# Layer-normalised block-masked linear times routed LoRA SiLU linear, plus residual

A Trainium2 kernel in Tile, and a series of changes to it. Each change is traced through the code, then its result is given.

The kernel normalises two batches of 1024 × 1024 activations and multiplies a block-masked linear by the SiLU of a linear whose weight is `worgT` plus a routed low-rank term, then adds the input. The float32 operands of both linears and of the low-rank product are split into two F32R parts, and TensorE accumulates three of the four part products in PSUM. Batch 0 runs as ordinary tiled products, while batch 1 is formed from 2 × 2 blocks with seven products per unit; its activations and its `y` weights are staged in the DRAM tiles `xv` and `yu`. `tc.manual_schedule` keeps TensorE, VectorE, ScalarE and GpSimd in code order, and slot releases and data dependencies become the semaphores between engines and DMAs. Several output and staging stores are collected in `late_stores` and issued on the ScalarE queue by `store_late`.

## The inputs

The reference program's inputs, by name, type and shape:

~~~text
L0_attn_data: float32 [2, 1024, 1024]
L0_attn_mask: int32 [1024, 1024]
L0_attn_weight: float32 [1024, 1024]
L0_attn_bias: float32 [1024]
L0_ffn_W_org: float32 [1024, 1024]
L0_ffn_lora_down: float32 [8, 1024, 64]
L0_ffn_lora_up: float32 [8, 64, 1024]
L0_ffn_lora_keys: float32 [8, 128]
L0_ffn_Wq: float32 [128, 1024]
~~~

## The kernel

This version passes the check below.

~~~python
import math
from contextlib import ExitStack
import concourse.bass as bass
import concourse.tile as tile
from concourse import mybir
from concourse._compat import with_exitstack
from concourse.masks import make_identity
F32 = mybir.dt.float32
F32R = mybir.dt.float32r
BF16 = mybir.dt.bfloat16
I32 = mybir.dt.int32
AF = mybir.ActivationFunctionType
ALU = mybir.AluOpType
AX = mybir.AxisListType
P = 128
B = 2
S = 1024
D = 1024
NKT = D // P
NH = 512
NQ = 256
TPB = S // P
E_, R_, KQ = 8, 64, 128
EPS = 1e-5
NWARM = 13
NWARM2 = 8
@with_exitstack
def kernel_body(
    ctx: ExitStack,
    tc: tile.TileContext,
    x: bass.AP,
    xT: bass.AP,
    mask: bass.AP,
    wT: bass.AP,
    bias: bass.AP,
    worgT: bass.AP,
    down: bass.AP,
    up: bass.AP,
    keysT: bass.AP,
    wq: bass.AP,
    wu: bass.AP,
    biasT: bass.AP,
    out: bass.AP,
):
    nc = tc.nc
    def open_pool(name, bufs=1, **kw):
        cm = tc.tile_pool(name=name, bufs=bufs, reuse_waits="tile", **kw)
        return cm, cm.__enter__()
    def close(*cms):
        for cm in cms:
            cm.__exit__(None, None, None)
    cpool = ctx.enter_context(tc.tile_pool(name="const", bufs=1))
    small = ctx.enter_context(tc.tile_pool(name="small", bufs=2))
    wpool = ctx.enter_context(tc.tile_pool(name="wslot", bufs=2))
    xpool = ctx.enter_context(tc.tile_pool(name="xg", bufs=2))
    natp = ctx.enter_context(tc.tile_pool(name="natf", bufs=1))
    dram = ctx.enter_context(tc.tile_pool(name="dram", bufs=1, space=bass.MemoryType.DRAM))
    late_cms = []
    for_late = lambda name, bufs: (late_cms.insert(0, open_pool(name, bufs)), late_cms[0][1])[1]
    c0pool = for_late("const0", 1)
    stash_p = for_late("stash", 8)
    stage_l = for_late("stage_l", 2)
    fold_cms = []
    for_fold = lambda name, bufs: (fold_cms.insert(0, open_pool(name, bufs, side="right")), fold_cms[0][1])[1]
    cupool = for_fold("cu", 5)
    stage = for_fold("stage", 2)
    ps_acc = ctx.enter_context(tc.tile_pool(name="ps_acc", bufs=4, space=bass.MemoryType.PSUM))
    ps_w = ctx.enter_context(tc.tile_pool(name="ps_w", bufs=2, space=bass.MemoryType.PSUM))
    ps_s = ctx.enter_context(tc.tile_pool(name="ps_s", bufs=2, space=bass.MemoryType.PSUM))
    ident = cpool.tile([P, P], F32, name="ident")
    make_identity(nc, ident)
    ones_r = c0pool.tile([P, P], F32R, name="ones_r")
    nc.vector.memset(ones_r.bitcast(F32), 1.0)
    inv_s = c0pool.tile([P, P], F32R, name="inv_s")
    nc.vector.memset(inv_s.bitcast(F32), 1.0 / S)
    mhalf = cpool.tile([P, 1], F32, name="mhalf")
    nc.vector.memset(mhalf, -0.5)
    ebase = cpool.tile([P, E_], F32, name="ebase")
    nc.vector.memset(ebase, math.e)
    misc = c0pool.tile([P, 3, NH], F32, name="misc")
    expand = misc[:, 0, :].bitcast(BF16)
    nc.vector.memset(expand, 1.0)
    ex4 = expand.rearrange("p (kb i) -> p kb i", i=32)
    nc.gpsimd.affine_select(
        out=ex4, in_=ex4, compare_op=ALU.is_ge, fill=0.0, base=0,
        pattern=[[-4, 32], [0, 32]], channel_multiplier=1,
    )
    nc.gpsimd.affine_select(
        out=ex4, in_=ex4, compare_op=ALU.is_ge, fill=0.0, base=3,
        pattern=[[4, 32], [0, 32]], channel_multiplier=-1,
    )
    pick4 = cpool.tile([P, 4], F32, name="pick4")
    nc.vector.tensor_reduce(pick4, ident.rearrange("p (a j) -> p j a", j=4), AX.X, ALU.add)
    keys_sb = c0pool.tile([P, E_], F32, name="keys_sb")
    bias_bc = c0pool.tile([P, D], F32, name="bias_bc")
    wq_sb = misc[:, 1:3, :].rearrange("p h n -> p (h n)")
    m_sb = cpool.tile([P, NKT, 32], F32, name="m_sb")
    rstd = cpool.tile([P, B * TPB], F32, name="rstd")
    bias_t = cpool.tile([P, NKT], F32, name="bias_t")
    xlate = [cupool.tile([P, D], F32, name="xlate", tag="cu") for _ in range(4)]
    acc = [cupool.tile([P, D], F32, name="acc0", tag="cu")]
    xg = {}
    means = {}
    raw = natp.tile([P, 7, 4, P], F32, name="raw")
    raw_flat = raw.rearrange("p a j n -> p (a j n)")
    turns = [0]
    def nat_tile(dt=F32):
        k = turns[0] % 3
        turns[0] += 1
        v = raw_flat[:, k * D : (k + 1) * D]
        return v if dt == F32 else v.bitcast(dt)
    stat = {}
    def bn(t, xn, h):
        if t not in stat:
            stat[t] = small.tile([P, 2, 6], F32, name="st", bufs=4)
        nc.vector.bn_stats(stat[t][:, h, :], xn[:, h * NH : (h + 1) * NH])
    def rstd_of(t):
        mv = small.tile([P, 2], F32, name="mv", bufs=10)
        nc.vector.bn_aggr(mv, stat[t])
        ve = small.tile([P, 1], F32, name="ve", bufs=3)
        nc.vector.tensor_scalar(ve, mv[:, 1:2], EPS, None, ALU.add)
        nc.gpsimd.tensor_tensor(rstd[:, t : t + 1], ve, mhalf, ALU.pow)
        means[t] = mv[:, 0:1]
    def shift_of(t):
        mr = small.tile([P, 1], F32, name="mr", bufs=3)
        nc.vector.tensor_scalar(mr, means[t], rstd[:, t : t + 1], -1.0, ALU.mult, ALU.mult)
        stat[t] = mr
    def norm(t, src, dst):
        nc.scalar.activation(dst, src, AF.Identity, bias=stat[t], scale=rstd[:, t : t + 1])
    def nat_stats(b, i):
        t = b * TPB + i
        xn = nat_tile()
        nc.sync.dma_start(xn, x[t * P : (t + 1) * P, :])
        bn(t, xn, 0)
        bn(t, xn, 1)
        rstd_of(t)
    def group(b, g):
        if (b, g) not in xg:
            xg[(b, g)] = xpool.tile([P, NKT, 2, NH], F32R, name="xgrp", tag="xg")
        return xg[(b, g)]
    turned = {}
    def turn(key, src_cols):
        pool, tag = ((ps_s, "ps_s"), (ps_w, "psw"))[len(turned) % 2]
        pt = pool.tile([P, 4, P], F32, name="pt", tag=tag)
        for k in range(4):
            nc.tensor.transpose(pt[:, k, :], src_cols(k), ident)
        turned[key] = pt
    mean_ps = {}
    staged = {}
    def spread_means(b, g):
        ps = ps_s.tile([P, 4, P], F32, name="mean_ps", tag="ps_s")
        for j in range(4):
            nc.tensor.transpose(ps[:, j, :], means[b * TPB + 4 * g + j].to_broadcast([P, P]), ident)
        ps = ps.rearrange("p j t -> p (j t)")
        mean_ps[(b, g)] = ps
    def xprep(b, g, kt):
        dst = group(b, g)
        t0 = b * S + g * NH
        st = stage.tile([P, NH], F32, name="xt", tag="st", bufs=6)
        nc.sync.dma_start(st, xT[kt * P : (kt + 1) * P, t0 : t0 + NH])
        nc.vector.tensor_tensor(st, st, mean_ps[(b, g)], ALU.subtract)
        nc.scalar.copy(dst[:, kt, 0, :], st)
        staged[("x", g, kt)] = st
    def xprep_lo(b, g, kt, eng=nc.vector):
        st = staged.pop(("x", g, kt))
        dst = group(b, g)
        eng.tensor_tensor(dst[:, kt, 1, :], st, dst[:, kt, 0, :].bitcast(F32), ALU.subtract)
    def xpreps(b, g, kts):
        for kt in kts:
            xprep(b, g, kt)
        for kt in kts:
            xprep_lo(b, g, kt)
    msum = {}
    spread = {}
    def mask_sum(qr, c, mt, eng, part=0):
        if qr not in msum:
            msum[qr] = small.tile([P, 2, 2], F32, name="s2")
        o = msum[qr][:, part, c : c + 1]
        if eng is nc.scalar:
            nc.scalar.activation(mt.bitcast(F32), mt, AF.Copy, accum_out=o)
        else:
            nc.vector.tensor_reduce(o, mt, AX.X, ALU.add)
    def mask_join(qr):
        m = msum[qr]
        nc.vector.tensor_tensor(m[:, 0, 1:2], m[:, 0, 1:2], m[:, 1, 1:2], ALU.add)
    def mask_spread(qr):
        r4 = small.tile([P, 2, 4], BF16, name="r4")
        nc.vector.scalar_tensor_tensor(
            r4, msum[qr][:, 0, :].unsqueeze(2).to_broadcast([P, 2, 4]), 0.0,
            pick4.unsqueeze(1).to_broadcast([P, 2, 4]), ALU.is_gt, ALU.mult,
        )
        spread[qr] = r4
    def mask_apply_mm(qr):
        r4 = spread[qr]
        mp = ps_s.tile([P, NKT, 8], F32, name="mp", tag="ps_s")
        for kt in range(NKT):
            nc.tensor.matmul(
                mp[:, kt, :], lhsT=expand[:, kt * P : (kt + 1) * P],
                rhs=r4.rearrange("p a b -> p (a b)"), start=True, stop=True,
            )
        spread[qr] = mp
    def mask_apply_cp(qr):
        nc.vector.tensor_copy(m_sb[:, :, 8 * qr : 8 * (qr + 1)], spread[qr])
    def mask_part(qr, c):
        mt = nat_tile(I32)
        nc.sync.dma_start(mt, mask[2 * qr + c])
        mask_sum(qr, c, mt, nc.scalar)
        if c == 1:
            mask_spread(qr)
            mask_apply_mm(qr)
            mask_apply_cp(qr)
    def new_slot():
        return wpool.tile([P, NKT, 2, NH], F32R, name="slot", tag="w")
    def s_mul(dst, h, kt):
        st = stage.tile([P, NH], F32, name="ws", tag="st", bufs=6)
        nc.sync.dma_start(st, wT[kt * P : (kt + 1) * P, h * NH : (h + 1) * NH])
        v = st.rearrange("p (b i) -> p b i", i=32)
        nc.vector.tensor_tensor(
            v, v, m_sb[:, kt, 16 * h : 16 * (h + 1)].unsqueeze(2).to_broadcast([P, 16, 32]), ALU.mult
        )
        nc.scalar.copy(dst[:, kt, 0, :], st)
        staged[("s", h, kt)] = st
    def s_lo(dst, h, kt):
        st = staged.pop(("s", h, kt))
        nc.vector.tensor_tensor(dst[:, kt, 1, :], st, dst[:, kt, 0, :].bitcast(F32), ALU.subtract)
    csel = {}
    def coeffs(b):
        def sums():
            xs = xsum
            rows = []
            for h in range(2):
                ps = ps_s.tile([P, 4, P], F32, name="xrow", tag="ps_s")
                for k in range(4):
                    nc.tensor.transpose(ps[:, k, :], xs[:, 4 * h + k : 4 * h + k + 1].to_broadcast([P, P]), ident)
                rows.append(ps.rearrange("p k i -> p (k i)"))
            csel[b] = rows
        def halves():
            hi = cupool.tile([P, 2, NH], F32R, name="mh", tag="cu")
            lo = cupool.tile([P, 2, NH], F32R, name="ml", tag="cu")
            for h in range(2):
                v = acc[b][:, h * NH : (h + 1) * NH]
                nc.scalar.copy(hi[:, h, :], v)
                nc.vector.tensor_tensor(lo[:, h, :], v, hi[:, h, :].bitcast(F32), ALU.subtract)
            csel[b] = hi, lo
        def query():
            qh = small.tile([P, 2], F32, name="qh")
            for h in range(2):
                if b == 0:
                    hi, lo = csel[b]
                    mp = ps_s.tile([P, NH], F32, name="mxp", tag="ps_s")
                    nc.tensor.matmul(mp, lhsT=inv_s, rhs=hi[:, h, :], start=True, stop=False)
                    nc.tensor.matmul(mp, lhsT=inv_s, rhs=lo[:, h, :], start=False, stop=True)
                else:
                    mp = csel[b][h]
                junk = stage_l.tile([P, NH], F32, name="junk", tag="g", bufs=2)
                nc.vector.scalar_tensor_tensor(
                    junk, mp, 1.0, wq_sb[:, h * NH : (h + 1) * NH], ALU.mult, ALU.mult, accum_out=qh[:, h : h + 1]
                )
            qb = small.tile([P, P], F32, name="qb", bufs=1)
            nc.vector.tensor_tensor(
                qb, qh[:, 0:1].to_broadcast([P, P]), qh[:, 1:2].to_broadcast([P, P]), ALU.add
            )
            csel[b] = qb
        def scores():
            sp = ps_s.tile([P, E_], F32, name="sp", tag="ps_s")
            nc.tensor.matmul(sp, lhsT=csel[b], rhs=keys_sb, start=True, stop=True)
            sc = small.tile([P, E_], F32, name="sc")
            nc.vector.tensor_scalar(sc, sp, (1.0 if b == 0 else 1.0 / S) / math.sqrt(KQ), None, ALU.mult)
            mx = small.tile([P, 1], F32, name="mx")
            nc.vector.tensor_reduce(mx, sc, AX.X, ALU.max)
            nc.vector.tensor_scalar(sc, sc, mx, None, ALU.subtract)
            ex = small.tile([P, E_], F32, name="ex")
            nc.gpsimd.tensor_tensor(ex, ebase, sc, ALU.pow)
            csel[b] = ex
        def soft():
            ex = csel[b]
            sm = small.tile([P, 1], F32, name="sm")
            nc.vector.tensor_reduce(sm, ex, AX.X, ALU.add)
            rs = small.tile([P, 1], F32, name="rs")
            nc.vector.reciprocal(rs, sm)
            c = small.tile([P, 4], F32, name="c")
            e2 = ex.rearrange("p (j two) -> p two j", two=2)
            for h in range(2):
                q = slice(64 * h, 64 * (h + 1))
                nc.vector.tensor_scalar(c[q, :], e2[q, h, :], rs[q, :], None, ALU.mult)
            csel[b] = c
        return (halves if b == 0 else sums), query, scores, soft
    cu = {}
    def scale_up(b, h):
        cu[(b, h)] = []
        for c in range(4):
            t = cupool.tile([P, 2, NH], F32R, name="cut", tag="cu")
            st = stage.tile([P, NH], F32, name="us", tag="st", bufs=6)
            nc.sync.dma_start(st, up[c * P : (c + 1) * P, h * NH : (h + 1) * NH])
            s = csel[b][:, c : c + 1]
            hi = t[:, 0, :]
            nc.scalar.activation(hi, st, AF.Copy, scale=s)
            nc.vector.scalar_tensor_tensor(
                t[:, 1, :], st, s, hi.bitcast(F32), ALU.mult, ALU.subtract
            )
            cu[(b, h)].append(t)
    def y_prep(b, h, kt):
        ds = stage.tile([P, 4, P], F32, name="ds", tag="st", bufs=6)
        nc.sync.dma_start(ds, down[kt])
        ws = stage.tile([P, NH], F32, name="wo", tag="st", bufs=6)
        nc.sync.dma_start(ws, worgT[kt * P : (kt + 1) * P, h * NH : (h + 1) * NH])
        dhi = stage.tile([P, 4, P], F32R, name="dhi", bufs=2)
        dlo = stage.tile([P, 4, P], F32R, name="dlo", bufs=2)
        nc.scalar.copy(dhi, ds)
        nc.vector.tensor_tensor(dlo, ds, dhi.bitcast(F32), ALU.subtract)
        staged[(b, h, kt)] = dhi, dlo, ws
    def y_mul(b, h, kt):
        dhi, dlo, ws = staged[(b, h, kt)]
        u = cu[(b, h)]
        ps = ps_w.tile([P, NH], F32, name="psw", tag="psw")
        for c in range(4):
            nc.tensor.matmul(ps, lhsT=dhi[:, c, :], rhs=u[c][:, 0, :], start=c == 0, stop=False)
            nc.tensor.matmul(ps, lhsT=dhi[:, c, :], rhs=u[c][:, 1, :], start=False, stop=False)
            nc.tensor.matmul(ps, lhsT=dlo[:, c, :], rhs=u[c][:, 0, :], start=False, stop=c == 3)
        staged[(b, h, kt)] = ps, ws
    def y_sum(b, h, kt):
        ps, ws = staged[(b, h, kt)]
        nc.vector.tensor_tensor(ws, ws, ps, ALU.add)
    def y_hi(dst, b, h, kt):
        nc.scalar.copy(dst[:, kt, 0, :], staged[(b, h, kt)][1])
    def y_add(dst, b, h, kt):
        y_sum(b, h, kt)
        y_hi(dst, b, h, kt)
    def y_lo(dst, b, h, kt):
        ps, ws = staged.pop((b, h, kt))
        nc.vector.tensor_tensor(dst[:, kt, 1, :], ws, dst[:, kt, 0, :].bitcast(F32), ALU.subtract)
    def y_fin(dst, b, h, kt):
        y_add(dst, b, h, kt)
        y_lo(dst, b, h, kt)
    stash = {}
    def open_gemm(b, i, w, c0=0, n=NH):
        ps = ps_acc.tile([P, NH], F32, name="acc_ps", tag="acc_ps")[:, :n]
        g, j = divmod(i, 4)
        xs = xg[(b, g)]
        cols = slice(j * P, (j + 1) * P)
        wc = slice(c0, c0 + n)
        def part(k0, k1):
            for kt in range(k0, k1):
                nc.tensor.matmul(ps, lhsT=xs[:, kt, 0, cols], rhs=w[:, kt, 0, wc], start=kt == 0, stop=False)
                nc.tensor.matmul(ps, lhsT=xs[:, kt, 0, cols], rhs=w[:, kt, 1, wc], start=False, stop=False)
                nc.tensor.matmul(ps, lhsT=xs[:, kt, 1, cols], rhs=w[:, kt, 0, wc], start=False, stop=kt == NKT - 1)
        return ps, part
    def gemm(b, i, w, c0=0, n=NH):
        ps, part = open_gemm(b, i, w, c0, n)
        part(0, NKT)
        return ps
    def s_evac(o, ps, b, i, c0, n):
        if b == 0 and i < 4:
            nc.vector.tensor_tensor(o, ps, bias_bc[:, c0 : c0 + n], ALU.add)
        else:
            t = b * TPB + i
            nc.vector.scalar_tensor_tensor(
                o, ps, rstd[:, t : t + 1], bias_bc[:, c0 : c0 + n], ALU.mult, ALU.add
            )
    def y_evac(o, ps, b, i):
        t = b * TPB + i
        nc.scalar.activation(o, ps, AF.Silu, scale=1.0 if t < 4 else rstd[:, t : t + 1])
    def quarter_evac(i, qr, ps):
        if qr == 0:
            stash[(0, 0, i)] = stash_p.tile([P, NH], F32, name="stash", tag="stash")
        c0 = qr * NQ
        s_evac(stash[(0, 0, i)][:, c0 : c0 + NQ], ps, 0, i, c0, NQ)
    def tile_evac(kind, b, h, i, ps):
        mine = stash_p.tile([P, NH], F32, name="stash", tag="stash")
        if kind == "s":
            s_evac(mine, ps, b, i, h * NH, NH)
        else:
            y_evac(mine, ps, b, i)
        stash[(b, h, i)] = mine
    def final_evac(kind, b, h, i, ps, res):
        t = b * TPB + i
        mine = stage_l.tile([P, NH], F32, name="mine", tag="g", bufs=2)
        if kind == "s":
            s_evac(mine, ps, b, i, h * NH, NH)
        else:
            y_evac(mine, ps, b, i)
        nc.vector.tensor_tensor(mine, mine, stash[(b, h, i)], ALU.mult)
        nc.vector.tensor_tensor(res, res, mine, ALU.add)
        late_stores.append((out[t * P : (t + 1) * P, h * NH : (h + 1) * NH], res))
    late_stores = []
    def store_late():
        while late_stores:
            nc.scalar.dma_start(*late_stores.pop(0))
    pending = []
    def flush():
        while pending:
            pending.pop(0)()
    def phase(kind, b, h, w, final, jobs):
        for i in range(TPB):
            t = b * TPB + i
            if final:
                res = stage_l.tile([P, NH], F32, name="res", tag="res", bufs=3)
                nc.sync.dma_start(res, x[t * P : (t + 1) * P, h * NH : (h + 1) * NH])
            flush()
            ps = gemm(b, i, w)
            if final:
                pending.append(J(final_evac, kind, b, h, i, ps, res))
            else:
                pending.append(J(tile_evac, kind, b, h, i, ps))
            for job in jobs(i):
                job()
    J = lambda f, *a: (lambda: f(*a))
    s0 = new_slot()
    ramp = wpool.tile([P, 4, 2, D], F32, name="ramp", tag="w")
    mh = [ramp[:, q, :, :].bitcast(I32) for q in range(2)]
    wh = [ramp[:, 2 + q, :, :].rearrange("p a (k n) -> p (a k) n", n=NQ) for q in range(2)]
    xr = [acc[0]] + [nat_tile() for _ in range(3)]
    xr += xlate
    g0 = group(0, 0)
    sums = {}
    squares = {}
    def x_load(i, parts=1):
        n = D // parts
        for h in range(parts):
            nc.sync.dma_start(xr[i][:, h * n : (h + 1) * n], x[i * P : (i + 1) * P, h * n : (h + 1) * n])
    def mask_load(q):
        for c in range(2):
            nc.sync.dma_start(mh[q][:, c, :], mask[2 * q + c])
    def w_load(q, k0):
        nc.sync.dma_start(
            wh[q][:, k0 : k0 + 4, :],
            wT[k0 * P : (k0 + 4) * P, q * NQ : (q + 1) * NQ].rearrange("(k p) n -> p k n", p=P),
        )
    def w_mul(q, k0, eng, n=2):
        v = wh[q][:, k0 : k0 + n, :].rearrange("p k (b i) -> p k b i", i=32)
        eng.tensor_tensor(
            v, v, m_sb[:, k0 : k0 + n, 8 * q : 8 * (q + 1)].unsqueeze(3).to_broadcast([P, n, 8, 32]), ALU.mult
        )
    def w_hi(q, k0, n=2):
        nc.scalar.copy(s0[:, k0 : k0 + n, 0, q * NQ : (q + 1) * NQ], wh[q][:, k0 : k0 + n, :])
    def w_lo(q, k0, eng=nc.vector, n=2):
        c = slice(q * NQ, (q + 1) * NQ)
        eng.tensor_tensor(
            s0[:, k0 : k0 + n, 1, c], wh[q][:, k0 : k0 + n, :], s0[:, k0 : k0 + n, 0, c].bitcast(F32), ALU.subtract
        )
    def x_turn(i, h):
        turn((i, h), lambda k: xr[i][:, (4 * h + k) * P : (4 * h + k + 1) * P])
    def x_hi(i, h):
        nc.scalar.copy(g0[:, 4 * h : 4 * h + 4, 0, i * P : (i + 1) * P], turned[(i, h)])
    def x_lo(i, h):
        c = slice(i * P, (i + 1) * P)
        nc.vector.tensor_tensor(
            g0[:, 4 * h : 4 * h + 4, 1, c], turned[(i, h)], g0[:, 4 * h : 4 * h + 4, 0, c].bitcast(F32), ALU.subtract
        )
    def x_stats(i, h):
        bn(i, xr[i], h)
    def mean_sum(i):
        sums[i] = small.tile([P, 1], F32, name="sum")
        nc.scalar.activation(xr[i], xr[i], AF.Copy, accum_out=sums[i])
    def mean_of(i):
        m = small.tile([P, 1], F32, name="mean")
        nc.vector.tensor_scalar(m, sums[i], 1.0 / D, None, ALU.mult)
        means[i] = m
    def square_sum(i, h):
        if h == 0:
            squares[i] = small.tile([P, 4], F32, name="sq")
            neg = small.tile([P, 1], F32, name="neg")
            nc.vector.tensor_scalar(neg, means[i], -1.0, None, ALU.mult)
            stat[i] = neg
        junk = stage_l.tile([P, NH], F32, name="junk", tag="g", bufs=2)
        for q in range(2):
            c = slice(h * NH + q * NQ, h * NH + (q + 1) * NQ)
            nc.scalar.activation(
                junk[:, :NQ], xr[i][:, c], AF.Square, bias=stat[i], accum_out=squares[i][:, 2 * h + q : 2 * h + q + 1]
            )
    def rstd_from(i):
        ve = small.tile([P, 1], F32, name="ve", bufs=3)
        nc.vector.tensor_reduce(ve, squares[i], AX.X, ALU.add)
        nc.vector.tensor_scalar(ve, ve, 1.0 / D, EPS, ALU.mult, ALU.add)
        nc.gpsimd.tensor_tensor(rstd[:, i : i + 1], ve, mhalf, ALU.pow)
    def x_norm(i):
        norm(i, xr[i], xr[i])
    def x_norm_half(i, h):
        v = xr[i][:, h * NH : (h + 1) * NH]
        norm(i, v, v)
    def add_acc(i, eng, h=None):
        c = slice(0, D) if h is None else slice(h * NH, (h + 1) * NH)
        eng.tensor_tensor(acc[0][:, c], acc[0][:, c], xr[i][:, c], ALU.add)
    with tc.manual_schedule(engines={mybir.EngineType.PE, mybir.EngineType.DVE, mybir.EngineType.Activation, mybir.EngineType.Pool}):
        x_load(0, 2)
        x_load(1)
        mask_load(0)
        w_load(0, 0)
        w_load(0, 4)
        x_load(2)
        mask_load(1)
        x_load(3)
        w_load(1, 0)
        w_load(1, 4)
        nc.sync.dma_start(bias_bc, bias.partition_broadcast(P))
        for i in range(4, 8):
            x_load(i)
        nc.sync.dma_start(wq_sb, wq)
        nc.sync.dma_start(keys_sb, keysT)
        nc.sync.dma_start(bias_t, biasT)
        warm = ps_acc.tile([P, 4, P], F32, name="warm", tag="acc_ps")
        def warm_up(n):
            for _ in range(n):
                nc.tensor.matmul(
                    warm, lhsT=ones_r, rhs=ones_r.unsqueeze(1).to_broadcast([P, 4, P]), start=True, stop=True
                )
        warm_up(NWARM)
        x_stats(0, 0)
        x_stats(0, 1)
        rstd_of(0)
        shift_of(0)
        x_norm_half(0, 0)
        x_norm_half(0, 1)
        x_turn(0, 0)
        x_turn(0, 1)
        warm_up(NWARM2)
        x_stats(1, 0)
        x_stats(1, 1)
        rstd_of(1)
        mask_sum(0, 0, mh[0][:, 0, :], nc.vector)
        x_hi(0, 0)
        mask_sum(0, 1, mh[0][:, 1, NH:], nc.scalar, 1)
        mask_sum(0, 1, mh[0][:, 1, :NH], nc.vector)
        mask_join(0)
        mask_spread(0)
        shift_of(1)
        mask_apply_mm(0)
        warm_up(2)
        mask_apply_cp(0)
        x_hi(0, 1)
        x_norm_half(1, 0)
        w_mul(0, 0, nc.vector, 1)
        w_mul(0, 1, nc.vector, 1)
        w_mul(0, 2, nc.gpsimd)
        x_lo(0, 0)
        x_turn(1, 0)
        warm_up(4)
        w_hi(0, 0, 1)
        w_hi(0, 1, 1)
        w_lo(0, 0, nc.vector, 1)
        w_lo(0, 1, nc.vector, 1)
        w_hi(0, 2)
        p0, t0 = open_gemm(0, 0, s0, 0, NQ)
        p1, t1 = open_gemm(0, 1, s0, 0, NQ)
        t0(0, 2)
        w_lo(0, 2)
        t0(2, 4)
        x_hi(1, 0)
        x_lo(1, 0)
        w_mul(0, 4, nc.gpsimd)
        w_mul(0, 6, nc.gpsimd)
        w_hi(0, 4)
        x_norm_half(1, 1)
        w_hi(0, 6)
        w_lo(0, 4, nc.gpsimd)
        w_lo(0, 6, nc.gpsimd)
        t1(0, 2)
        x_turn(1, 1)
        t1(2, 4)
        x_lo(0, 1)
        x_hi(1, 1)
        x_stats(2, 0)
        x_stats(2, 1)
        rstd_of(2)
        mask_sum(1, 0, mh[1][:, 0, :], nc.scalar)
        t0(4, 8)
        x_lo(1, 1)
        shift_of(2)
        add_acc(1, nc.gpsimd)
        x_norm_half(2, 0)
        x_norm_half(2, 1)
        x_stats(3, 0)
        x_stats(3, 1)
        t1(4, 7)
        x_turn(2, 0)
        t1(7, 8)
        x_hi(2, 0)
        x_turn(2, 1)
        rstd_of(3)
        x_lo(2, 0)
        x_hi(2, 1)
        shift_of(3)
        add_acc(2, nc.gpsimd)
        x_norm_half(3, 0)
        x_norm_half(3, 1)
        x_lo(2, 1)
        mask_sum(1, 1, mh[1][:, 1, :], nc.vector)
        mask_spread(1)
        p2, t2 = open_gemm(0, 2, s0, 0, NQ)
        t2(0, 4)
        x_turn(3, 0)
        t2(4, 6)
        x_hi(3, 0)
        mask_apply_mm(1)
        t2(6, 8)
        x_turn(3, 1)
        x_lo(3, 0)
        x_hi(3, 1)
        mask_apply_cp(1)
        for k0 in range(0, 8, 2):
            w_mul(1, k0, nc.vector if k0 < 4 else nc.gpsimd)
        x_lo(3, 1)
        p3, t3 = open_gemm(0, 3, s0, 0, NQ)
        t3(0, 8)
        for k0 in range(0, 8, 2):
            w_hi(1, k0)
        mean_sum(6)
        mean_sum(7)
        w_lo(1, 0)
        quarter_evac(0, 0, p0)
        w_lo(1, 2)
        w_lo(1, 4, nc.gpsimd)
        w_lo(1, 6, nc.gpsimd)
        x_stats(4, 0)
        x_stats(4, 1)
        x_stats(5, 0)
        rstd_of(4)
        quarter_evac(1, 0, p1)
        x_stats(5, 1)
        q0, u0 = open_gemm(0, 0, s0, NQ, NQ)
        u0(0, 8)
        shift_of(4)
        x_norm(4)
        rstd_of(5)
        mean_of(6)
        mean_of(7)
        q1, u1 = open_gemm(0, 1, s0, NQ, NQ)
        u1(0, 3)
        spread_means(0, 1)
        u1(3, 8)
        add_acc(3, nc.gpsimd)
        quarter_evac(2, 0, p2)
        shift_of(5)
        xprep(0, 1, 0)
        xprep(0, 1, 1)
        x_norm(5)
        xprep_lo(0, 1, 0)
        quarter_evac(3, 0, p3)
        q2, u2 = open_gemm(0, 2, s0, NQ, NQ)
        u2(0, 8)
        q3, u3 = open_gemm(0, 3, s0, NQ, NQ)
        u3(0, 8)
        for kt in range(2, 6):
            xprep(0, 1, kt)
            xprep_lo(0, 1, kt - 1, nc.gpsimd if kt == 4 else nc.vector)
            if kt == 4:
                quarter_evac(0, 1, q0)
            square_sum(6 + (kt - 2) // 2, kt % 2)
        xprep(0, 1, 6)
        xprep_lo(0, 1, 5, nc.gpsimd)
        xprep(0, 1, 7)
        xprep_lo(0, 1, 6)
        xprep_lo(0, 1, 7)
        quarter_evac(1, 1, q1)
        rstd_from(6)
        rstd_from(7)
        q4, u4 = open_gemm(0, 4, s0)
        u4(0, 8)
        shift_of(6)
        shift_of(7)
        x_norm(6)
        x_norm(7)
        add_acc(4, nc.vector)
        quarter_evac(2, 1, q2)
        add_acc(5, nc.vector)
        quarter_evac(3, 1, q3)
        add_acc(6, nc.vector)
        for h in range(2):
            add_acc(7, nc.vector, h)
        halves, query, scores, soft = coeffs(0)
        halves()
        y00 = new_slot()
        q5, u5 = open_gemm(0, 5, s0)
        u5(0, 8)
        q6, u6 = open_gemm(0, 6, s0)
        u6(0, 4)
        query()
        tile_evac("s", 0, 0, 4, q4)
        y_prep(0, 0, 0)
        u6(4, 7)
        scores()
        tile_evac("s", 0, 0, 5, q5)
        soft()
        scale_up(0, 0)
        y_prep(0, 0, 1)
        u6(7, 8)
        tile_evac("s", 0, 0, 6, q6)
        q7, u7 = open_gemm(0, 7, s0)
        u7(0, 8)
        for k in range(NKT):
            y_mul(0, 0, k)
            if k == 0:
                tile_evac("s", 0, 0, 7, q7)
            y_sum(0, 0, k)
            if k + 2 < NKT:
                y_prep(0, 0, k + 2)
            y_hi(y00, 0, 0, k)
            y_lo(y00, 0, 0, k)
        def mix_jobs(dst, b, h, i):
            if i == 0:
                y_prep(b, h, 0)
            if i + 1 < NKT:
                y_prep(b, h, i + 1)
            y_mul(b, h, i)
            if i + 1 < NKT:
                pending.insert(0, J(y_add, dst, b, h, i))
                pending.append(J(y_lo, dst, b, h, i))
            else:
                pending.insert(0, J(y_fin, dst, b, h, i))
        y01 = new_slot()
        def jobs_b(i):
            if i == 0:
                yield J(scale_up, 0, 1)
            yield J(mix_jobs, y01, 0, 1, i)
            yield J(store_late)
            if i < 4:
                yield J(mask_part, 2 + i // 2, i % 2)
            for t in ((0,), (1, 2), (3, 4), (5,), (6, 7), (), (), ())[i]:
                yield J(nat_stats, 1, t)
            if i == 4:
                yield J(wide_load, 0, 0)
                yield J(wide_load, 0, 1)
            if i == 5:
                yield J(spread_stats)
                yield J(wide_a, 0)
            if i == 6:
                yield J(wide_b, 0)
            if i == 7:
                yield J(wide_load, 1, 0)
                yield J(wide_load, 1, 1)
        xv = dram.tile([4, P, 7, NH], F32, name="xv")
        yu = dram.tile([4, P, 4, 4, P], F32, name="yu")
        xsum = small.tile([P, NKT], F32, name="xsum", bufs=1)
        rows = {}
        def spread_stats():
            for what, col in (("mean", lambda t: means[t]), ("rstd", lambda t: rstd[:, t : t + 1])):
                rows[what] = nat_tile().rearrange("p (g n) -> p g n", g=2)
                for g in range(2):
                    ps = ps_s.tile([P, 4, P], F32, name="row_ps", tag="ps_s")
                    for j in range(4):
                        nc.tensor.transpose(ps[:, j, :], col(TPB + 4 * g + j).to_broadcast([P, P]), ident)
                    nc.scalar.copy(rows[what][:, g, :], ps.rearrange("p j t -> p (j t)"))
        wide = {}
        def wide_load(j, half):
            if half == 0:
                pair = lambda n: cupool.tile([P, 2, NH], F32, name=n, tag="cu")
                if j == 0:
                    tt = [stash_p.tile([P, NH], F32, name="tt", tag="stash") for _ in range(2)]
                    wide[0] = pair("ac"), tt, nat_tile().rearrange("p (g n) -> p g n", g=2)
                elif j == 1:
                    ac, bd, tt = pair("ac"), pair("bd"), pair("tt")
                    wide[1] = ac, [tt[:, 0], tt[:, 1]], bd
                elif j == 2:
                    tt = pair("tt")
                    wide[2] = wide[0][0], [tt[:, 0], tt[:, 1]], wide[0][2]
                else:
                    wide[3] = wide[1]
            kt = j + 4 * half
            t = wide[j][2 * half]
            nc.sync.dma_start(t.rearrange("p g n -> p (g n)"), xT[kt * P : (kt + 1) * P, S : 2 * S])
        def wide_norm(j, half):
            t = wide[j][2 * half]
            nc.vector.tensor_tensor(t, t, rows["mean"], ALU.subtract)
            nc.vector.scalar_tensor_tensor(
                t, t, 1.0, rows["rstd"], ALU.mult, ALU.mult, accum_out=xsum[:, j + 4 * half : j + 4 * half + 1]
            )
        def sub(o, a, b):
            nc.vector.tensor_tensor(o, a, b, ALU.subtract)
        def fresh():
            return stage.tile([P, NH], F32, name="xt", tag="st", bufs=6)
        def wide_a(j):
            wide_norm(j, 0)
        def wide_b(j):
            wide_norm(j, 1)
            ac, (t1, t2), bd = wide[j]
            sub(t1, ac[:, 1], ac[:, 0])
            sub(t2, bd[:, 1], t1)
            sub(ac[:, 1], bd[:, 1], ac[:, 1])
            t4 = stash_p.tile([P, NH], F32, name="t4", tag="stash") if j == 0 else fresh()
            sub(t4, bd[:, 0], t2)
            late_stores.append((xv[j, :, 0:2, :], ac))
            late_stores.append((xv[j, :, 2:4, :], bd))
            for k, t in ((4, t1), (5, t2), (6, t4)):
                late_stores.append((xv[j, :, k, :], t))
        phase("y", 0, 0, y00, True, jobs_b)
        s1 = new_slot()
        steps = coeffs(1)
        def jobs_c(i):
            yield J(s_mul, s1, 1, i)
            yield J(store_late)
            yield J(s_lo, s1, 1, i)
            if i in (1, 3):
                yield J(wide_load, (i + 3) // 2, 0)
                yield J(wide_load, (i + 3) // 2, 1)
            if i < 6:
                yield J((wide_a, wide_b)[i % 2], 1 + i // 2)
            if i == 6:
                yield steps[0]
                yield steps[1]
            if i == 7:
                yield steps[2]
                yield steps[3]
                yield J(scale_up, 1, 0)
        phase("y", 0, 1, y01, False, jobs_c)
        folds = [(h, kt) for h in range(2) for kt in range(NKT)]
        def fold(n):
            h, kt = folds[n]
            if n + 1 < len(folds):
                y_prep(1, *folds[n + 1])
            store_late()
            y_mul(1, h, kt)
            flush()
            y_sum(1, h, kt)
            ps, ws = staged.pop((1, h, kt))
            late_stores.append((
                yu[:, :, 2 * h + kt // 4, kt % 4, :].rearrange("u p n -> p u n"),
                ws.rearrange("p (u n) -> p u n", n=P),
            ))
            if n == NKT - 1:
                scale_up(1, 1)
        xw = {}
        XV = (0, 2, 3, 4, 5, 1, 6)
        def fill(j, m, pool=None):
            if j not in xw:
                home, tag = ((wpool, "w"), (xpool, "xg"), (xpool, "xg"), (wpool, "w"))[j]
                xw[j] = home.tile([P, 7, 2, NH], F32R, name="xw", tag=tag)
            if pool is None:
                st = misc[:, len(spare) % 3, :]
                spare.append(m)
            else:
                st = pool.tile([P, NH], F32, name="xs")
            nc.sync.dma_start(st, xv[j, :, XV[m], :])
            nc.scalar.copy(xw[j][:, m, 0, :], st)
            nc.vector.tensor_tensor(xw[j][:, m, 1, :], st, xw[j][:, m, 0, :].bitcast(F32), ALU.subtract)
        spare = []
        ORDER_X = (0, 3, 4, 1, 5, 2, 6)
        def s_tile(i):
            res = stage_l.tile([P, NH], F32, name="res", tag="res", bufs=3)
            nc.sync.dma_start(res, x[i * P : (i + 1) * P, NH:])
            store_late()
            flush()
            ps = gemm(0, i, s1)
            pending.append(J(final_evac, "s", 0, 1, i, ps, res))
        units = [("s", 0), ("y", 0), ("y", 1), ("s", 1), ("y", 2), ("s", 2), ("y", 3), ("s", 3)]
        opools = [None, None]
        ow = {}
        def unit_load(u, i):
            kind, p = units[u]
            src = wu[p] if kind == "s" else yu[p].rearrange("p a j n -> p (a j n)")
            c = slice(2 * i * NH, 2 * (i + 1) * NH)
            nc.sync.dma_start(raw_flat[:, c], src[:, c])
        def unit_mask(u, i):
            kind, p = units[u]
            if kind == "y":
                return
            v = raw[:, 2 * i : 2 * i + 2].rearrange("p a j (b n) -> p (a j) b n", n=32)
            c0 = 4 * (p + 4 * i)
            nc.vector.tensor_tensor(
                v, v, m_sb[:, :, c0 : c0 + 4].unsqueeze(3).to_broadcast([P, NKT, 4, 32]), ALU.mult
            )
        def unit_sum(i):
            o, a, b, op = (
                (4, 2, 3, ALU.add), (5, 4, 0, ALU.subtract), (6, 1, 5, ALU.subtract), (2, 0, 2, ALU.subtract)
            )[i]
            nc.vector.tensor_tensor(raw[:, o], raw[:, a], raw[:, b], op)
        def unit_split(u, a, b):
            if u not in ow:
                ow[u] = opools[u % 2].tile([P, 7, 2, 4, P], F32R, name="ow")
            o = ow[u]
            nc.scalar.copy(o[:, a:b, 0], raw[:, a:b])
            nc.vector.tensor_tensor(o[:, a:b, 1], raw[:, a:b], o[:, a:b, 0].bitcast(F32), ALU.subtract)
        def unit_jobs(u):
            if u >= len(units):
                return [[] for _ in range(7)]
            ahead = [J(unit_load, u + 1, i) for i in range(2)] if u + 1 < len(units) else []
            return [
                [],
                [J(unit_mask, u, 0), J(unit_mask, u, 1)],
                [J(unit_sum, i) for i in range(4)],
                [J(unit_split, u, 0, 2)],
                [J(unit_split, u, 4, 6)],
                [J(unit_split, u, 2, 4)] + ahead,
                [J(unit_split, u, 6, 7)],
            ]
        for_unit0 = unit_jobs(0)
        early = for_unit0[1] + for_unit0[2]
        y_prep(1, *folds[0])
        done = 0
        filled = [0, 0]
        def fills(j, n):
            for _ in range(n):
                fill(j, ORDER_X[filled[j]])
                filled[j] += 1
        for i, n in enumerate((4, 4, 3, 3, 2)):
            s_tile(i)
            for k in range(n):
                fold(done)
                done += 1
                if i < 3 and (i == 2 or k in (1, 3)):
                    fills(0, 1)
                if i > 2 and (i == 4 or k):
                    fills(1, 1)
                if i in (2, 3):
                    early.pop(0)()
            if i == 0:
                unit_load(0, 0)
                unit_load(0, 1)
        fills(1, 1)
        store_late()
        close(*[cm for cm, _ in fold_cms])
        cm_o0, opools[0] = open_pool("o0", 1, side="right")
        cm_xs, xs_pool = open_pool("xs", 4, side="right")
        for k in (3, 4, 5, 6):
            for job in for_unit0[k]:
                job()
        s_tile(5)
        for k in range(2):
            fill(1, ORDER_X[5 + k], xs_pool)
        s_tile(6)
        s_tile(7)
        gates = {}
        held = {}
        pools_b1 = {}
        def out_tile(u, i, t, ps):
            kind, p = units[u]
            n = p + 4 * i
            bias = bias_t[:, n : n + 1]
            if u % 2 == 0:
                g = pools_b1["gate"].tile([P, NH], F32, name="gate")
                if kind == "s":
                    nc.scalar.activation(g, ps, AF.Identity, bias=bias)
                else:
                    nc.scalar.activation(g, ps, AF.Silu)
                gates[(p, i, t)] = g
                return
            g = gates.pop((p, i, t))
            res = held.pop((i, t))
            if kind == "s":
                nc.vector.scalar_tensor_tensor(g, ps, bias, g, ALU.add, ALU.mult)
            else:
                y = pools_b1["tmp"].tile([P, NH], F32, name="yt", tag="yt", bufs=1)
                nc.scalar.activation(y, ps, AF.Silu)
                nc.vector.tensor_tensor(g, g, y, ALU.mult)
            nc.vector.tensor_tensor(res, res, g, ALU.add)
            nc.sync.dma_start(out[S + n * P : S + (n + 1) * P, t * NH : (t + 1) * NH], res)
        def res_load(u, i, t):
            if u % 2 == 1:
                n = units[u][1] + 4 * i
                res = pools_b1["tmp"].tile([P, NH], F32, name="rest", tag="rest", bufs=3)
                nc.sync.dma_start(res, xT[n * P : (n + 1) * P, S + t * NH : S + (t + 1) * NH])
                held[(i, t)] = res
        def product(u, a, m, ps, start, js=range(4)):
            o = ow[u]
            for j in js:
                for k, (wl, xl) in enumerate(((0, 0), (0, 1), (1, 0))):
                    nc.tensor.matmul(
                        ps, lhsT=o[:, a, wl, j, :], rhs=xw[j][:, m, xl, :],
                        start=start and j == 0 and k == 0, stop=j == 3 and k == 2, skip_group_check=True,
                    )
        def snap(ps, tag):
            t = pools_b1["tmp2"].tile([P, NH], F32, name=tag, tag=tag, bufs=1)
            nc.scalar.copy(t, ps)
            return t
        def quad(u, ahead, behind=()):
            def after(k):
                for job in behind[k : k + 1]:
                    for f in job:
                        f()
            def slot(k):
                for job in ahead[k]:
                    job()
            pa = ps_acc.tile([P, NH], F32, name="acc_ps", tag="acc_ps")
            if u == 0:
                py = ps_s.tile([P, NH], F32, name="py", tag="ps_s")
                product(u, 0, 0, pa, True, (0, 1))
                product(u, 4, 3, py, True, (0, 1))
                product(u, 0, 0, pa, True, (2, 3))
            else:
                product(u, 0, 0, pa, True)
            after(0)
            pb = ps_acc.tile([P, NH], F32, name="acc_ps", tag="acc_ps")
            nc.scalar.copy(pb, pa)
            slot(0)
            if u == 0:
                product(u, 4, 3, py, True, (2, 3))
            else:
                py = ps_s.tile([P, NH], F32, name="py", tag="ps_s")
                product(u, 4, 3, py, True)
            after(1)
            s5 = snap(py, "s5")
            res_load(u, 0, 0)
            slot(1)
            product(u, 5, 4, pb, False)
            after(2)
            s2 = snap(pb, "s2")
            nc.vector.tensor_tensor(py, py, s2, ALU.add)
            res_load(u, 0, 1)
            slot(2)
            product(u, 1, 1, pa, False)
            after(3)
            out_tile(u, 0, 0, pa)
            res_load(u, 1, 1)
            slot(3)
            product(u, 2, 5, pb, False)
            after(4)
            nc.scalar.copy(pa, pb)
            nc.vector.tensor_tensor(pb, pb, s5, ALU.add)
            slot(4)
            product(u, 6, 2, py, False)
            out_tile(u, 0, 1, py)
            out_tile(u, 1, 1, pb)
            res_load(u, 1, 0)
            slot(5)
            product(u, 3, 6, pa, False)
            out_tile(u, 1, 0, pa)
            slot(6)
        for m in ORDER_X[:2]:
            for j in (2, 3):
                fill(j, m, xs_pool)
        flush()
        close(*[cm for cm, _ in late_cms])
        cm_o1, opools[1] = open_pool("o1", 1)
        cm_g, pools_b1["gate"] = open_pool("gate", 4)
        cm_t2, pools_b1["tmp2"] = open_pool("tmp2", 1)
        ahead = unit_jobs(1)
        behind = [[J(fill, j, m, xs_pool) for j in (2, 3)] for m in ORDER_X[2:]]
        behind[1].insert(0, store_late)
        quad(0, ahead, behind)
        close(cm_xs)
        cm_t, pools_b1["tmp"] = open_pool("tmp", 1, side="right")
        for u in range(1, len(units)):
            quad(u, unit_jobs(u + 1))
        close(cm_t, cm_o0, cm_t2, cm_g, cm_o1)
_ORDER = ["x", "xT", "mask", "wT", "bias", "worgT", "down", "up", "keysT", "wq", "wu", "biasT"]
def _layout(inputs):
    import numpy as np
    a = {k: np.asarray(v) for k, v in inputs.items()}
    x = a["L0_attn_data"].reshape(B * S, D)
    mask = a["L0_attn_mask"].reshape(8, 4, 32, 32, 32).transpose(0, 3, 1, 2, 4).reshape(8, P, D)
    down = (
        a["L0_ffn_lora_down"].transpose(0, 2, 1).reshape(4, P, NKT, P).transpose(2, 1, 0, 3)
    )
    return {
        "x": x,
        "xT": x.T,
        "mask": mask,
        "wT": a["L0_attn_weight"].T,
        "bias": a["L0_attn_bias"],
        "worgT": a["L0_ffn_W_org"].T,
        "down": down,
        "up": a["L0_ffn_lora_up"].reshape(E_ * R_, D),
        "keysT": a["L0_ffn_lora_keys"].T,
        "wq": a["L0_ffn_Wq"],
        "wu": a["L0_attn_weight"].T.reshape(2, 4, P, 2, 4, P).transpose(4, 2, 3, 0, 1, 5).reshape(4, P, 16 * P),
        "biasT": a["L0_attn_bias"].reshape(NKT, P).T,
    }
def kernel(**inputs):
    import numpy as np
    import concourse.bacc as bacc
    from concourse.bass_utils import run_bass_kernel_spmd
    nc = bacc.Bacc("TRN2", target_bir_lowering=False, num_devices=1, dynamic_dma_scratch_size=SCRATCH)
    arrays, args = {}, []
    laid = _layout(inputs)
    for name in _ORDER:
        v = np.ascontiguousarray(laid[name])
        arrays[f"in_{name}_dram"] = v
        args.append(
            nc.dram_tensor(f"in_{name}_dram", v.shape, mybir.dt.from_np(v.dtype), kind="ExternalInput").ap()
        )
    args.append(nc.dram_tensor("out_0_dram", (B * S, D), F32, kind="ExternalOutput").ap())
    with tile.TileContext(nc, schedule_with_timeline_sim=True) as tc:
        kernel_body(tc, *args)
    r = run_bass_kernel_spmd(nc, [arrays], core_ids=[0])
    o = r.results[0]["out_0_dram"].reshape(B, S, D)
    return np.stack([o[0], o[1].T])
SCRATCH = 1024
~~~

## The check

Each version is built for the chip and then run in the instruction-level simulator with its race detector on. The run must end, and the outputs must be finite and agree with the reference within bounds. A version can fail by a data race (a PSUM bank conflict among them), a semaphore race, a deadlock, NaN or inf, wrong values, a read of memory that it has not written, or a refusal by the build. The simulator fills memory that was never written with NaN and refuses most reads of bytes that still belong to an earlier tile. Tile gives a tile its slot at its first write; tiles of one tag take their slots in the order in which the code first writes them, while other ready work may be reordered; a deadlock over slots is found when the kernel is built.

## Change 1, to the kernel above

~~~diff
--- before.py
+++ after.py
@@ -309,26 +309,38 @@
         nc.scalar.copy(dhi, ds)
         nc.vector.tensor_tensor(dlo, ds, dhi.bitcast(F32), ALU.subtract)
         staged[(b, h, kt)] = dhi, dlo, ws
+    def y_seed(b, h, kt):
+        dhi, dlo, ws = staged[(b, h, kt)]
+        ps = ps_w.tile([P, NH], F32, name="psw", tag="psw")
+        nc.scalar.copy(ps, ws)
+        staged[(b, h, kt)] = dhi, dlo, ws, ps
     def y_mul(b, h, kt):
-        dhi, dlo, ws = staged[(b, h, kt)]
+        dhi, dlo = staged[(b, h, kt)][:2]
         u = cu[(b, h)]
-        ps = ps_w.tile([P, NH], F32, name="psw", tag="psw")
+        if (b, h) == (0, 0) and kt < 2:
+            ps = ps_w.tile([P, NH], F32, name="psw", tag="psw")
+        elif len(staged[(b, h, kt)]) == 3:
+            y_seed(b, h, kt)
+        seeded = len(staged[(b, h, kt)]) == 4
+        if seeded:
+            ps = staged[(b, h, kt)][3]
         for c in range(4):
-            nc.tensor.matmul(ps, lhsT=dhi[:, c, :], rhs=u[c][:, 0, :], start=c == 0, stop=False)
-            nc.tensor.matmul(ps, lhsT=dhi[:, c, :], rhs=u[c][:, 1, :], start=False, stop=False)
-            nc.tensor.matmul(ps, lhsT=dlo[:, c, :], rhs=u[c][:, 0, :], start=False, stop=c == 3)
-        staged[(b, h, kt)] = ps, ws
-    def y_sum(b, h, kt):
-        ps, ws = staged[(b, h, kt)]
-        nc.vector.tensor_tensor(ws, ws, ps, ALU.add)
+            for k, (d, ul) in enumerate(((dhi, 0), (dhi, 1), (dlo, 0))):
+                nc.tensor.matmul(
+                    ps, lhsT=d[:, c, :], rhs=u[c][:, ul, :], start=not seeded and c == 0 and k == 0, stop=c == 3 and k == 2,
+                    skip_group_check=seeded,
+                )
+        if not seeded:
+            ws = staged[(b, h, kt)][2]
+            nc.vector.tensor_tensor(ws, ws, ps, ALU.add)
+            ps = ws
+        staged[(b, h, kt)] = ps
     def y_hi(dst, b, h, kt):
-        nc.scalar.copy(dst[:, kt, 0, :], staged[(b, h, kt)][1])
-    def y_add(dst, b, h, kt):
-        y_sum(b, h, kt)
-        y_hi(dst, b, h, kt)
+        nc.scalar.copy(dst[:, kt, 0, :], staged[(b, h, kt)])
+    y_add = y_hi
     def y_lo(dst, b, h, kt):
-        ps, ws = staged.pop((b, h, kt))
-        nc.vector.tensor_tensor(dst[:, kt, 1, :], ws, dst[:, kt, 0, :].bitcast(F32), ALU.subtract)
+        ps = staged.pop((b, h, kt))
+        nc.vector.tensor_tensor(dst[:, kt, 1, :], ps, dst[:, kt, 0, :].bitcast(F32), ALU.subtract)
     def y_fin(dst, b, h, kt):
         y_add(dst, b, h, kt)
         y_lo(dst, b, h, kt)
@@ -691,7 +703,6 @@
             y_mul(0, 0, k)
             if k == 0:
                 tile_evac("s", 0, 0, 7, q7)
-            y_sum(0, 0, k)
             if k + 2 < NKT:
                 y_prep(0, 0, k + 2)
             y_hi(y00, 0, 0, k)
@@ -809,9 +820,12 @@
                 y_prep(1, *folds[n + 1])
             store_late()
             y_mul(1, h, kt)
+            if n + 1 < len(folds):
+                y_seed(1, *folds[n + 1])
             flush()
-            y_sum(1, h, kt)
-            ps, ws = staged.pop((1, h, kt))
+            ps = staged.pop((1, h, kt))
+            ws = stage.tile([P, NH], F32, name="wo", tag="st", bufs=6)
+            nc.scalar.copy(ws, ps)
             late_stores.append((
                 yu[:, :, 2 * h + kt // 4, kt % 4, :].rearrange("u p n -> p u n"),
                 ws.rearrange("p (u n) -> p u n", n=P),
@@ -1002,7 +1016,6 @@
             res_load(u, 1, 1)
             slot(3)
             product(u, 2, 5, pb, False)
-            after(4)
             nc.scalar.copy(pa, pb)
             nc.vector.tensor_tensor(pb, pb, s5, ALU.add)
             slot(4)
@@ -1014,18 +1027,17 @@
             product(u, 3, 6, pa, False)
             out_tile(u, 1, 0, pa)
             slot(6)
-        for m in ORDER_X[:2]:
-            for j in (2, 3):
-                fill(j, m, xs_pool)
+        for j in (2, 3):
+            fill(j, ORDER_X[0], xs_pool)
         flush()
         close(*[cm for cm, _ in late_cms])
         cm_o1, opools[1] = open_pool("o1", 1)
         cm_g, pools_b1["gate"] = open_pool("gate", 4)
         cm_t2, pools_b1["tmp2"] = open_pool("tmp2", 1)
         ahead = unit_jobs(1)
-        behind = [[J(fill, j, m, xs_pool) for j in (2, 3)] for m in ORDER_X[2:]]
-        behind[1].insert(0, store_late)
-        quad(0, ahead, behind)
+        for k in range(6):
+            ahead[k] = [J(fill, j, ORDER_X[k + 1], xs_pool) for j in (2, 3)] + ahead[k]
+        quad(0, ahead)
         close(cm_xs)
         cm_t, pools_b1["tmp"] = open_pool("tmp", 1, side="right")
         for u in range(1, len(units)):
~~~

The change seeds the `psw` accumulations with `worgT` through a ScalarE copy, folds out of PSUM, and moves the last `fill` calls from `behind` into the `ahead` slots of `quad(0)`. Two things are to be checked: whether every entry `final_evac` appends to `late_stores` is issued by a later `store_late`, and whether the `has_written` bits of both `ps_w` banks are set when a seeded group starts.

`s_tile(i)` calls `store_late()` and then `flush()`, which for i = 6 and 7, with no fold in between, runs the `final_evac` of tile i - 1 and appends its `res`. So `s_tile(6)` appends tile 5, `s_tile(7)` stores tile 5 and appends tile 6, and the `flush()` ahead of `close(*[cm for cm, _ in late_cms])` appends tile 7. The one call that came afterwards was `behind[1].insert(0, store_late)`, which the diff deletes; the `ahead` lists hold only `fill` and unit jobs. No DMA ever writes `out` rows 768 to 1023, columns 512 to 1023.

For `(b, h) == (0, 0) and kt < 2` the group still opens with `start=True`. Each such product covers 128 partitions × 512 F32, a whole bank, and kt = 1 takes the second `psw` slot because the vector add of kt = 0 has yet to read the first. The Trainium skill, page "PSUM — Partial Sum Buffer", says ScalarE writes leave `has_written` alone and a matmul clears it only with `first_mm` set; no later `psw` matmul has `start=True`. The seeds hold, but two output blocks keep the NaN of unwritten memory.

Verdict: it produces NaN or inf.

Result: the version produced NaN or inf.

~~~text
output 0 (2, 1024, 1024): relative error nan (under 2e-2 is asked for); farthest at (0, 768, 512): nan for -0.08646045625209808; 131072 of 2097152 elements are not finite
~~~

## Change 2, to the kernel above

~~~diff
--- before.py
+++ after.py
@@ -789,11 +789,11 @@
             yield J(s_mul, s1, 1, i)
             yield J(store_late)
             yield J(s_lo, s1, 1, i)
-            if i in (1, 3):
-                yield J(wide_load, (i + 3) // 2, 0)
-                yield J(wide_load, (i + 3) // 2, 1)
-            if i < 6:
-                yield J((wide_a, wide_b)[i % 2], 1 + i // 2)
+            if i < 6 and i % 2 == 0:
+                yield J(wide_load, 1 + i // 2, 0)
+                yield J(wide_load, 1 + i // 2, 1)
+            if i < 7:
+                yield J((wide_b, wide_a)[i % 2], (i + 1) // 2)
             if i == 6:
                 yield steps[0]
                 yield steps[1]
@@ -824,11 +824,7 @@
             if j not in xw:
                 home, tag = ((wpool, "w"), (xpool, "xg"), (xpool, "xg"), (wpool, "w"))[j]
                 xw[j] = home.tile([P, 7, 2, NH], F32R, name="xw", tag=tag)
-            if pool is None:
-                st = misc[:, len(spare) % 3, :]
-                spare.append(m)
-            else:
-                st = pool.tile([P, NH], F32, name="xs")
+            st = fresh() if pool is None else pool.tile([P, NH], F32, name="xs")
             nc.sync.dma_start(st, xv[j, :, XV[m], :])
             nc.scalar.copy(xw[j][:, m, 0, :], st)
             nc.vector.tensor_tensor(xw[j][:, m, 1, :], st, xw[j][:, m, 0, :].bitcast(F32), ALU.subtract)
~~~

The change reschedules `wide_load`, `wide_a` and `wide_b` in `jobs_c` and has early `fill` calls stage through `fresh()` instead of `misc`. Two things are to be checked: whether `jobs_b` and `jobs_c` together apply `wide_a` and `wide_b` exactly once to each loaded j, and whether the six `st` slots serve `y_prep`, `scale_up`, `fold` and `fill` without a circular wait.

`jobs_b` loads j = 0 at i = 4, runs `wide_a` on it at i = 5 and `wide_b` at i = 6, and loads j = 1 at i = 7. In `jobs_c`, `(wide_b, wide_a)[i % 2], (i + 1) // 2` gives b(0), a(1), b(1), a(2), b(2), a(3), b(3) for i = 0 to 6. The second load of j = 1 only brings the same data into new tiles, but `wide_b(0)` runs twice.

The second run applies `wide_norm(0, 1)` to a `bd` that is already normalised, so column 4 of `xsum` is wrong too, and it combines that with an `ac[:, 1]` that already holds the earlier difference. The first set of `xv[0]` stores goes out at i = 7 of `jobs_b`, the second at the `store_late` of i = 1 in `jobs_c`, so the second remains. `fill(0, m)` reads it.

On the `st` slots, only the `ws` tiles of folds n - 1 and n wait on later lines when `y_prep` starts in fold n; four of six stay usable, and each `fill` tile is freed by its own copy and subtract. No circle forms, but batch 1 multiplies a corrupted j = 0 block.

Verdict: it gives wrong values.

Result: the version gave wrong values.

~~~text
output 0 (2, 1024, 1024): relative error 1.646e-01 (under 2e-2 is asked for); farthest at (1, 1020, 899): -18.105594635009766 for -1.104152798652649
~~~

## Change 3, to the kernel above

~~~diff
--- before.py
+++ after.py
@@ -740,21 +740,20 @@
                     for j in range(4):
                         nc.tensor.transpose(ps[:, j, :], col(TPB + 4 * g + j).to_broadcast([P, P]), ident)
                     nc.scalar.copy(rows[what][:, g, :], ps.rearrange("p j t -> p (j t)"))
+        late_stores = []
+        def store_late():
+            while late_stores:
+                nc.scalar.dma_start(*late_stores.pop(0))
         wide = {}
         def wide_load(j, half):
             if half == 0:
-                pair = lambda n: cupool.tile([P, 2, NH], F32, name=n, tag="cu")
-                if j == 0:
-                    tt = [stash_p.tile([P, NH], F32, name="tt", tag="stash") for _ in range(2)]
-                    wide[0] = pair("ac"), tt, nat_tile().rearrange("p (g n) -> p g n", g=2)
-                elif j == 1:
-                    ac, bd, tt = pair("ac"), pair("bd"), pair("tt")
-                    wide[1] = ac, [tt[:, 0], tt[:, 1]], bd
-                elif j == 2:
-                    tt = pair("tt")
-                    wide[2] = wide[0][0], [tt[:, 0], tt[:, 1]], wide[0][2]
+                if j >= 2:
+                    wide[j] = wide[j - 2]
+                elif j == 0:
+                    bd = nat_tile().rearrange("p (g n) -> p g n", g=2)
+                    wide[0] = [cupool.tile([P, 2, NH], F32, name=n, tag="cu") for n in ("ac", "tt")] + [bd]
                 else:
-                    wide[3] = wide[1]
+                    wide[1] = [cupool.tile([P, 2, NH], F32, name=n, tag="cu") for n in ("ac", "tt", "bd")]
             kt = j + 4 * half
             t = wide[j][2 * half]
             nc.sync.dma_start(t.rearrange("p g n -> p (g n)"), xT[kt * P : (kt + 1) * P, S : 2 * S])
@@ -772,16 +771,15 @@
             wide_norm(j, 0)
         def wide_b(j):
             wide_norm(j, 1)
-            ac, (t1, t2), bd = wide[j]
-            sub(t1, ac[:, 1], ac[:, 0])
-            sub(t2, bd[:, 1], t1)
+            ac, tt, bd = wide[j]
+            sub(tt[:, 0], ac[:, 1], ac[:, 0])
+            sub(tt[:, 1], bd[:, 1], tt[:, 0])
             sub(ac[:, 1], bd[:, 1], ac[:, 1])
-            t4 = stash_p.tile([P, NH], F32, name="t4", tag="stash") if j == 0 else fresh()
-            sub(t4, bd[:, 0], t2)
-            late_stores.append((xv[j, :, 0:2, :], ac))
-            late_stores.append((xv[j, :, 2:4, :], bd))
-            for k, t in ((4, t1), (5, t2), (6, t4)):
-                late_stores.append((xv[j, :, k, :], t))
+            t4 = fresh()
+            sub(t4, bd[:, 0], tt[:, 1])
+            for k, t in ((0, ac), (2, bd), (4, tt)):
+                late_stores.append((xv[j, :, k : k + 2, :], t))
+            late_stores.append((xv[j, :, 6, :], t4))
         phase("y", 0, 0, y00, True, jobs_b)
         s1 = new_slot()
         steps = coeffs(1)
~~~

The change redefines `late_stores` and `store_late` locally, takes `tt` from `cupool`, reuses the `wide` buffers of j - 2, and stores `tt` as one pair. Two things are to be checked: whether `tt` can get a `cu` slot at its first write without a circular wait involving the `cut` tiles, and whether each reused buffer's `late_stores` entries are issued before it is overwritten.

`tt` of j = 0 is first written by `sub(tt[:, 0], ac[:, 1], ac[:, 0])` at i = 6 of `jobs_b`, when the five `cu` slots hold four `cut` tiles and `ac`. VectorE waits there for `y_mul(0, 1, 7)`, the last reader of those four. That product needs `dhi` and `dlo` from `y_prep` at i = 6, the `psw` slot of product 5, summed in the flush opening i = 6, and a preceding `gemm` whose accumulator slot was evacuated in the flush of i = 4. All of these precede the wait, so TensorE proceeds. Four slots then serve `tt`, and `ac`, `bd`, `tt` of j = 1: five of five. The next `cut` tiles come at i = 7 of `jobs_c`.

The new `late_stores` rebinds the same variable of `kernel_body`, whose list is still empty, so `final_evac` sees it. Entries of j = 0 are issued at i = 7 of `jobs_b`, before `wide_load(2, 0)` at i = 1 of `jobs_c`. Those of j = 1 are appended at i = 1 and issued at i = 2, before `wide_load(3, 0)` at i = 3. Those of j = 2 and 3 go out at i = 4 and 6.

Verdict: it passes the check.

Result: the version passed the check.

## Change 4, to the kernel above

~~~diff
--- before.py
+++ after.py
@@ -309,26 +309,38 @@
         nc.scalar.copy(dhi, ds)
         nc.vector.tensor_tensor(dlo, ds, dhi.bitcast(F32), ALU.subtract)
         staged[(b, h, kt)] = dhi, dlo, ws
+    def y_seed(b, h, kt):
+        dhi, dlo, ws = staged[(b, h, kt)]
+        ps = ps_w.tile([P, NH], F32, name="psw", tag="psw")
+        nc.scalar.copy(ps, ws)
+        staged[(b, h, kt)] = dhi, dlo, ws, ps
     def y_mul(b, h, kt):
-        dhi, dlo, ws = staged[(b, h, kt)]
+        dhi, dlo = staged[(b, h, kt)][:2]
         u = cu[(b, h)]
-        ps = ps_w.tile([P, NH], F32, name="psw", tag="psw")
+        if (b, h) == (0, 0) and kt < 2:
+            ps = ps_w.tile([P, NH], F32, name="psw", tag="psw")
+        elif len(staged[(b, h, kt)]) == 3:
+            y_seed(b, h, kt)
+        seeded = len(staged[(b, h, kt)]) == 4
+        if seeded:
+            ps = staged[(b, h, kt)][3]
         for c in range(4):
-            nc.tensor.matmul(ps, lhsT=dhi[:, c, :], rhs=u[c][:, 0, :], start=c == 0, stop=False)
-            nc.tensor.matmul(ps, lhsT=dhi[:, c, :], rhs=u[c][:, 1, :], start=False, stop=False)
-            nc.tensor.matmul(ps, lhsT=dlo[:, c, :], rhs=u[c][:, 0, :], start=False, stop=c == 3)
-        staged[(b, h, kt)] = ps, ws
-    def y_sum(b, h, kt):
-        ps, ws = staged[(b, h, kt)]
-        nc.vector.tensor_tensor(ws, ws, ps, ALU.add)
+            for k, (d, ul) in enumerate(((dhi, 0), (dhi, 1), (dlo, 0))):
+                nc.tensor.matmul(
+                    ps, lhsT=d[:, c, :], rhs=u[c][:, ul, :], start=not seeded and c == 0 and k == 0, stop=c == 3 and k == 2,
+                    skip_group_check=seeded,
+                )
+        if not seeded:
+            ws = staged[(b, h, kt)][2]
+            nc.vector.tensor_tensor(ws, ws, ps, ALU.add)
+            ps = ws
+        staged[(b, h, kt)] = ps
     def y_hi(dst, b, h, kt):
-        nc.scalar.copy(dst[:, kt, 0, :], staged[(b, h, kt)][1])
-    def y_add(dst, b, h, kt):
-        y_sum(b, h, kt)
-        y_hi(dst, b, h, kt)
+        nc.scalar.copy(dst[:, kt, 0, :], staged[(b, h, kt)])
+    y_add = y_hi
     def y_lo(dst, b, h, kt):
-        ps, ws = staged.pop((b, h, kt))
-        nc.vector.tensor_tensor(dst[:, kt, 1, :], ws, dst[:, kt, 0, :].bitcast(F32), ALU.subtract)
+        ps = staged.pop((b, h, kt))
+        nc.vector.tensor_tensor(dst[:, kt, 1, :], ps, dst[:, kt, 0, :].bitcast(F32), ALU.subtract)
     def y_fin(dst, b, h, kt):
         y_add(dst, b, h, kt)
         y_lo(dst, b, h, kt)
@@ -691,7 +703,6 @@
             y_mul(0, 0, k)
             if k == 0:
                 tile_evac("s", 0, 0, 7, q7)
-            y_sum(0, 0, k)
             if k + 2 < NKT:
                 y_prep(0, 0, k + 2)
             y_hi(y00, 0, 0, k)
@@ -809,9 +820,12 @@
                 y_prep(1, *folds[n + 1])
             store_late()
             y_mul(1, h, kt)
+            if n + 1 < len(folds):
+                y_seed(1, *folds[n + 1])
             flush()
-            y_sum(1, h, kt)
-            ps, ws = staged.pop((1, h, kt))
+            ps = staged.pop((1, h, kt))
+            ws = stage.tile([P, NH], F32, name="wo", tag="st", bufs=6)
+            nc.scalar.copy(ws, ps)
             late_stores.append((
                 yu[:, :, 2 * h + kt // 4, kt % 4, :].rearrange("u p n -> p u n"),
                 ws.rearrange("p (u n) -> p u n", n=P),
~~~

The change starts most `y_mul` accumulations from a ScalarE copy of `ws` in PSUM, dropping `y_sum`, and has `fold` copy the result to a new `st` tile. Two things are to be checked: whether the `has_written` bits are set across each `psw` bank when its seeded matmuls run, and whether `y_seed` for the next fold always finds a `psw` slot whose readers precede it.

`ps_w` has two one-bank slots. Products kt = 0 and 1 of `(0, 0)` open with `start=True` and write 128 partitions × 512 columns; kt = 1 gets the second slot, since the vector add of kt = 0 has still to read the first when TensorE moves on. Every bit of both banks is then set. Afterwards the only matmuls into `psw` are those of `y_mul`, always with `start` false. The Trainium skill, page "PSUM — Partial Sum Buffer", states that ScalarE writes do not touch the bits and that a matmul without `first_mm` adds where they are set, so each product is added to its `ws` seed.

In `fold(n)`, `y_prep` has already staged fold n + 1, and `y_seed` follows `y_mul` of fold n. One slot holds product n; the other held product n - 1, whose reader `nc.scalar.copy(ws, ps)` stands in the previous fold. `fold(0)` seeds inside `y_mul`, after the flush in the second `phase` has emitted `y_fin` of kt = 7. In the `(0, 0)` loop, product k takes the slot of k - 2, whose readers come two iterations earlier. In `mix_jobs`, product i - 1 is read in the flush opening iteration i.

Verdict: it passes the check.

Result: the version passed the check.

## Change 5, on top of change 4

~~~diff
--- before.py
+++ after.py
@@ -838,20 +838,14 @@
             if j not in xw:
                 home, tag = ((wpool, "w"), (xpool, "xg"), (xpool, "xg"), (wpool, "w"))[j]
                 xw[j] = home.tile([P, 7, 2, NH], F32R, name="xw", tag=tag)
-            if pool is None:
-                st = misc[:, len(spare) % 3, :]
-                spare.append(m)
-            else:
-                st = pool.tile([P, NH], F32, name="xs")
+            st = fresh() if pool is None else pool.tile([P, NH], F32, name="xs")
             nc.sync.dma_start(st, xv[j, :, XV[m], :])
             nc.scalar.copy(xw[j][:, m, 0, :], st)
             nc.vector.tensor_tensor(xw[j][:, m, 1, :], st, xw[j][:, m, 0, :].bitcast(F32), ALU.subtract)
-        spare = []
         ORDER_X = (0, 3, 4, 1, 5, 2, 6)
         def s_tile(i):
             res = stage_l.tile([P, NH], F32, name="res", tag="res", bufs=3)
             nc.sync.dma_start(res, x[i * P : (i + 1) * P, NH:])
-            store_late()
             flush()
             ps = gemm(0, i, s1)
             pending.append(J(final_evac, "s", 0, 1, i, ps, res))
~~~

The change stages the early `fill` calls in `st` tiles from `fresh()` rather than `misc`, and removes `store_late` from `s_tile`. Two things are to be checked: whether the `res` tiles waiting in `late_stores` fit the three `res` slots and are stored before their memory is rewritten, and whether the six `st` slots cover `y_prep`, `fold` and `fill` without a circular wait.

Each `s_tile` for i = 0 to 4 is followed by 4, 4, 3, 3 or 2 folds. The first fold's `flush()` runs `final_evac` and appends `res`; the second fold's `store_late()` issues it, before the next `s_tile`. The call after `fills(1, 1)` issues the last `yu` store. Tiles 5, 6 and 7 then collect three `res` entries in three slots, and no further tile has tag `res`. `store_late` in `behind[1]` runs at `after(1)` of `quad(0)`. The pools opened over the closed ones are first written later: `snap(py, "s5")` directly after it, `gate` after `after(3)`, `ow[1]` in `slot(3)`.

For `st`, `ds` is freed inside `y_prep`, `wo` by `y_seed` in the same fold, and each `us` or `fill` tile by its own ScalarE and VectorE reads. Only the copied `ws` of fold n lasts until `store_late` in fold n + 1. Up to seven tiles may start in between (four `us`, one `fill`, `ds` and `wo`), and they draw on the five other slots from the free pool. None of the reads that free those slots depends on the pending store, so no circle closes.

Verdict: it passes the check.

Result: the version passed the check.
